# A change to a kernel

A Trainium2 kernel in raw Bass. Each change is traced through the code before it is run; then its result is given, and at the end why.

## The inputs

From the reference program:

~~~python
kernel_name = 'mk_lm_tower_d2_tok_ids256_r4_93718d'
~~~

The reference program's inputs, by name, type and shape:

~~~text
x: int32 [32, 512]
L0_tok_freq_bands: float32 [32]
L0_tok_w1: float32 [64, 128]
L0_tok_b1: float32 [128]
L0_tok_gamma: float32 [128]
L0_tok_beta: float32 [128]
L0_tok_w2: float32 [128, 64]
L0_tok_b2: float32 [64]
L0_attn_w_qkv: float32 [64, 192]
L0_attn_b_qkv: float32 [192]
L0_attn_w_proj: float32 [64, 64]
L0_attn_b_proj: float32 [64]
L0_ffn_router_w: float32 [8, 64]
L0_ffn_w1: float32 [8, 64, 64]
L0_ffn_b1: float32 [8, 64]
L0_ffn_w2: float32 [8, 64, 64]
L0_ffn_b2: float32 [8, 64]
L1_attn_Wqkv: float32 [64, 192]
L1_attn_bqkv: float32 [192]
L1_ffn_Wr: float32 [64, 8]
L1_ffn_br: float32 [8]
L1_ffn_W1: float32 [8, 64, 64]
L1_ffn_b1: float32 [8, 64]
L1_ffn_g1: float32 [8, 64]
L1_ffn_be1: float32 [8, 64]
L1_ffn_m1: float32 [8, 64]
L1_ffn_v1: float32 [8, 64]
L1_ffn_W2: float32 [8, 64, 64]
L1_ffn_b2: float32 [8, 64]
L1_ffn_g2: float32 [8, 64]
L1_ffn_be2: float32 [8, 64]
L1_ffn_m2: float32 [8, 64]
L1_ffn_v2: float32 [8, 64]
L1_ffn_Wo: float32 [8, 64, 64]
L1_ffn_bo: float32 [8, 64]
~~~

## The kernel

This version passes the check below. Parts that the changes do not touch are left out, as marked.

~~~python
from contextlib import ExitStack
import numpy as np
import concourse.bass as bass
from concourse import mybir
F32 = mybir.dt.float32
F32R = mybir.dt.float32r
BF16 = mybir.dt.bfloat16
I32 = mybir.dt.int32
ALU = mybir.AluOpType
ACT = mybir.ActivationFunctionType
AX = mybir.AxisListType.X
NB, T, D = 32, 512, 64
NP = NB // 2
HID = 2 * D
NF = D // 2
NE = 8
EP = NE // 2
NH, DH = 8, 8
KW, DIL = 31, 2
TG = T // DIL
QT = 32
NT = TG // QT
WIN = 64
LN_EPS = 1e-5
BN_EPS = 1e-3
NEG = -1.0e30
ALPHA = 0.99
# ... lines 28 to 34 stand in the diff
for _name, _n in CONST_PARTS:
    CONST_AT[_name] = (_at, _n)
    _at += _n
CONST_COLS = _at
FIRST_CONST = CONST_AT["center"][0]
def constants():
    c = {}
    c["ident"] = np.eye(128)
    block = np.kron(np.eye(2), np.full((D, D), 1.0 / D))
    c["center"] = np.eye(128) - block
    c["mean64"] = block
    c["mean128"] = np.full((128, 128), 1.0 / HID)
    t = np.arange(T)[:, None] * np.arange(NF)[None, :] % T * (2 * np.pi / T)
    dft = np.concatenate([np.cos(t), -np.sin(t)], 1)
    c["dft"] = dft.reshape(4, 128, 2 * NF).transpose(1, 0, 2).reshape(128, -1)
    step = np.float32(2.0 * np.pi / T)
# ... lines 51 to 58 stand in the diff
            p = half * 128 + r
            first = min(max(p - KW // 2, 0), TG - KW) - window_start(p // QT)
            mask[half, r, first:first + KW] = 0.0
    c["winmask"] = mask.transpose(1, 0, 2).reshape(128, -1)
    c["headmask"] = np.kron(np.ones((2, 1)), np.kron(np.eye(NH), np.ones((DH, 1))))
    v = np.zeros((128, 18))
    v[:WIN, 0:8] = v[WIN:2 * WIN, 8:16] = 1.0
    v[:WIN, 16] = v[WIN:2 * WIN, 17] = 1.0
    c["vmask"] = v
    c["rank"] = np.broadcast_to(np.arange(NE, 0, -1), (128, NE))
    pick = np.zeros((128, 2, EP, 128))
    for b in range(2):
        for part in range(2):
            for e in range(NE):
                pick[(b * 2 + part) * NE + e, b, e // 2, (e % 2) * 64:(e % 2) * 64 + 64] = 1.0
    c["pick"] = pick.reshape(128, -1)
    return np.ascontiguousarray(np.concatenate([c[n] for n, _ in CONST_PARTS], 1).astype(np.float32))
class Buffers:
    pass
def allocate(nc, ctx):
    s = Buffers()
    def sb(name, shape, dt=F32):
        return ctx.enter_context(nc.sbuf_tensor(name, shape, dt))
    s.const = sb("const", [128, CONST_COLS])
    s.h = sb("h", [128, NP, T])
    s.z = sb("z", [128, NB, T])
    s.pick = sb("pick_r", [128, 2, EP, 128], F32R)
    s.winmask = sb("winmask_b", [128, 2, NH, WIN], BF16)
    s.ident_b = sb("ident_b", [128, 128], BF16)
    s.shift = sb("shift_r", [128, T], F32R)
    s.w1s = sb("tok_w1s", [128, HID])
    s.phase = sb("tok_phase", [128, NB])
    s.tok_bias = sb("tok_bias", [128, NB])
    s.tok_w2 = sb("tok_w2", [128, D])
    s.a0_qkh = sb("a0_qkh", [128, 128], F32R)
    s.a0_qkl = sb("a0_qkl", [128, 128], F32R)
    s.a0_wv = sb("a0_wv", [128, 128])
    s.a0_wp = sb("a0_wp", [128, 128])
    s.moe_wr = sb("moe_wr", [128, 128])
    s.moe_w1h = sb("moe_w1h", [128, EP, 128], F32R)
    s.moe_w1l = sb("moe_w1l", [128, EP, 128], F32R)
    s.moe_w2 = sb("moe_w2", [128, EP, D])
    s.moe_b2h = sb("moe_b2h", [128, 128], F32R)
    s.moe_b2l = sb("moe_b2l", [128, 128], F32R)
    s.a1_qkh = sb("a1_qkh", [128, 2, 128], F32R)
    s.a1_qkl = sb("a1_qkl", [128, 2, 128], F32R)
    s.a1_wv = sb("a1_wv", [128, 128])
    s.a1_bv = sb("a1_bv", [128, 2, D])
    s.f1_wr = sb("f1_wr", [128, 128])
    s.f1_br = sb("f1_br", [128, NE])
    s.f1_w1h = sb("f1_w1h", [128, EP, 128], F32R)
    s.f1_w1l = sb("f1_w1l", [128, EP, 128], F32R)
    s.f1_w2 = sb("f1_w2", [128, EP, 128])
    s.f1_wo = sb("f1_wo", [128, EP, D])
    s.f1_wdup = sb("f1_wdup", [128, EP, 2, D])
    s.f1_w = s.z[:, NP:NP + EP, :]
# ... lines 115 to 121 stand in the diff
        n = int(np.prod(shape))
        at += n
        return s.raw[:, at - n:at]
    s.raw_moe_w1, s.raw_f1_w1, s.raw_moe_b2, s.raw_a1_qk = part(NE, D), part(NE, D), part(128), part(2, 2, D)
    s.raw_bo, s.raw_a0_qk = part(EP, D), part(2 * D)
    s.bn_var, s.bn_scale, s.bn_shift = [part(2, EP).rearrange("p (k e) -> p k e", k=2) for _ in range(3)]
    s.loaded = ctx.enter_context(nc.semaphore("loaded"))
    s.bn_ready = ctx.enter_context(nc.semaphore("bn_ready"))
    s.eps = sb("eps", [128, 1])
    s.one = sb("one", [128, 1])
    s.cols = sb("cols", [128, 64])
    return s
COLS = {n: i for i, n in enumerate([
    "gamma", "beta", "tok_b2", "a0_bq", "a0_bk", "a0_bv", "a0_bp", "a1_bq", "a1_bk", "freq"])}
for _k, _n in enumerate(["moe_b1", "f1_b1", "f1_g1", "f1_be1", "f1_m1", "f1_v1", "f1_b2", "f1_g2", "f1_be2", "f1_m2", "f1_v2"]):
    COLS[_n] = 12 + EP * _k
def const(s, name, rows=128):
    at, n = CONST_AT[name]
    return s.const[0:rows, at:at + n]
def col(s, name, k=0):
    return s.cols[:, COLS[name] + k:COLS[name] + k + 1]
def cols4(s, name):
    return s.cols[:, COLS[name]:COLS[name] + EP]
def column(ap):
    return ap.rearrange("(p a) -> p a", a=1)
def later_loads(s, a):
    experts = lambda t, e: t.rearrange("p (e d) -> p e d", e=e)
    loads = []
    for e2 in range(2):
        n = 64 * e2
        hf = slice(n, n + 64)
        for name, src in [("tok_b2", a["L0_tok_b2"]), ("a0_bq", a["L0_attn_b_qkv"][0:D]), ("a0_bk", a["L0_attn_b_qkv"][D:2 * D]),
                          ("a0_bv", a["L0_attn_b_qkv"][2 * D:3 * D]), ("a0_bp", a["L0_attn_b_proj"]), ("a1_bq", a["L1_attn_bqkv"][0:D]),
                          ("a1_bk", a["L1_attn_bqkv"][D:2 * D])]:
            loads.append((s.cols[hf, COLS[name]:COLS[name] + 1], column(src)))
        for name, key in [("f1_v1", "L1_ffn_v1"), ("f1_v2", "L1_ffn_v2"), ("moe_b1", "L0_ffn_b1"), ("f1_b1", "L1_ffn_b1"), ("f1_g1", "L1_ffn_g1"),
                          ("f1_be1", "L1_ffn_be1"), ("f1_m1", "L1_ffn_m1"), ("f1_b2", "L1_ffn_b2"), ("f1_g2", "L1_ffn_g2"),
                          ("f1_be2", "L1_ffn_be2"), ("f1_m2", "L1_ffn_m2")]:
            loads.append((s.cols[hf, COLS[name]:COLS[name] + EP], a[key].rearrange("(p two) h -> two h p", two=2)[e2]))
        loads.append((s.raw_a0_qk[hf, :], a["L0_attn_w_qkv"][:, 0:2 * D]))
        loads.append((s.a0_wv[hf, hf], a["L0_attn_w_qkv"][:, 2 * D:3 * D]))
        loads.append((s.a0_wp[hf, hf], a["L0_attn_w_proj"]))
        loads.append((s.moe_wr[hf, NE * e2:NE * e2 + NE], a["L0_ffn_router_w"].rearrange("e d -> d e")))
        loads.append((experts(s.raw_moe_w1[hf, :], NE), a["L0_ffn_w1"].rearrange("e d h -> d e h")))
        loads.append((experts(s.raw_f1_w1[hf, :], NE), a["L1_ffn_W1"].rearrange("e d h -> d e h")))
        loads.append((s.a1_wv[hf, hf], a["L1_attn_Wqkv"][:, 2 * D:3 * D]))
        loads.append((s.f1_wr[hf, 0:NE], a["L1_ffn_Wr"]))
        qk = s.raw_a1_qk[hf, :].rearrange("p (n c e) -> p n c e", n=2, c=2)
        for c in range(2):
            loads.append((qk[:, :, c, :], a["L1_attn_Wqkv"][:, 0:2 * D].rearrange("d (n e) -> d n e", n=2)))
# ... lines 172 to 174 left out
        loads.append((experts(s.raw_bo[n:n + 1, :], EP), a["L1_ffn_bo"].rearrange("(p two) d -> two p d", two=2)[e2:e2 + 1]))
        for part in range(2):
            r = (e2 * 2 + part) * NE
            loads.append((s.raw_moe_b2[r:r + NE, hf], a["L0_ffn_b2"]))
        loads.append((s.a1_bv[:, e2, :], a["L1_attn_bqkv"][2 * D:3 * D].partition_broadcast(128)))
    loads.append((s.f1_br[:], a["L1_ffn_br"].partition_broadcast(128)))
    return loads
def prepare(nc, s, a):
    with ExitStack() as ctx:
        def sb(name, shape, dt=F32):
            return ctx.enter_context(nc.sbuf_tensor(name, shape, dt))
        def sem(name):
            return ctx.enter_context(nc.semaphore(name))
        x_in = sb("x_in", [NB, T], I32)
        signal = sb("signal", [NB, T])
# ... lines 190 to 192 left out
        power = sb("power", [NB, NF])
# ... lines 194 to 200 left out
        ps = [ctx.enter_context(nc.psum_tensor(f"prep_ps{n}", [128, 512], F32)) for n in range(5)]
# ... lines 202 to 208 left out
        w1_loads += [(s.w1s[32 * n:32 * n + 32, :], w1[NF:D, :]) for n in range(4)]
        w1_loads += [(s.cols[0:NF, COLS["freq"]:COLS["freq"] + 1], column(a["L0_tok_freq_bands"]))]
        others = [(s.const[:, FIRST_CONST:], a["const"][:, FIRST_CONST:]), (col(s, "gamma"), column(a["L0_tok_gamma"])),
                  (col(s, "beta"), column(a["L0_tok_beta"])), (s.tok_w2[:], a["L0_tok_w2"])]
        cleared = [s.cols, s.a0_wv, s.a0_wp, s.moe_wr, s.a1_wv, s.f1_wr, s.f1_w2, s.raw]
# ... lines 214 to 225 left out
        def _(sc):
            sc.dma_start(s.const[:, 0:FIRST_CONST], a["const"][:, 0:FIRST_CONST]).then_inc(const_loaded, 16)
# ... lines 228 to 234 left out
            nc.scalar.activation(mag[:], power[:], ACT.Sqrt).then_inc(act, 1)
        @block.tensor
        def _(te):
            te.wait_ge(const_loaded, 16)
            te.wait_ge(dve, SIGNAL)
            for c in range(4):
                nc.tensor.transpose(ps[0][:, c * NB:(c + 1) * NB], signal[:, c * 128:(c + 1) * 128],
                                    const(s, "ident", NB)[:, 0:NB]).then_inc(pe, 1)
# ... lines 243 to 248 left out
            nc.tensor.transpose(ps[2][:, 0:NB], sincos[:].rearrange("p a b -> p (a b)"),
                                const(s, "ident", NB)[:, 0:NB]).then_inc(pe, 1)
            nc.tensor.transpose(ps[3][0:NF, 0:NB], mag[:], const(s, "ident", NB)[:, 0:NB]).then_inc(pe, 1)
# ... lines 252 to 340 left out
def done(n):
    return n + (1 + CREDITS)
def give_credits(eng, *semaphores):
    for sem in semaphores:
        eng.sem_inc(sem, CREDITS)
def row(t, n):
    return t[:, bass.ds(n, 1), :].rearrange("p a b -> p (a b)")
# ... lines 348 to 352 left out
    def of(self, size):
        return self.turn * (self.unroll // size) + self.offset // size
def staggered(eng, count, unroll, *stages):
    most = max(lead for lead, _ in stages)
    for n in range(-most, 0):
        for lead, stage in stages:
            if n + lead >= 0:
                stage(Step(0, n + lead, unroll))
    last = max(1, -(-most // unroll))
    turns = count // unroll - last
    with eng.Fori(0, turns) as turn:
        for k in range(unroll):
            for lead, stage in stages:
                stage(Step(turn, k + lead, unroll))
    for k in range(last * unroll):
        for lead, stage in stages:
            if k + lead < last * unroll:
                stage(Step(turns, k + lead, unroll))
# ... lines 371 to 373 left out
def spectral_norm(nc, s, a):
    with ExitStack() as ctx:
        def sb(name, shape, dt=F32):
            return [ctx.enter_context(nc.sbuf_tensor(f"sn_{name}{k}", shape, dt)) for k in range(4)]
        def ps(name):
            return [ctx.enter_context(nc.psum_tensor(f"sn_{name}{k}", [128, T], F32)) for k in range(4)]
        def sem(name):
            return ctx.enter_context(nc.semaphore("sn_" + name))
# ... lines 382 to 388 left out
        def _(pool):
            give_credits(pool, s_wh)
            def weights(at):
# ... lines 392 to 395 left out
                nc.gpsimd.tensor_tensor(wh[k][:], s.w1s[:], phase.broadcast_to([128, HID]), ALU.mult).then_inc(s_wh, 1)
            staggered(nc.gpsimd, NB, 4, (0, weights))
            pool.wait_ge(s.loaded, 16 * len(loads))
            nc.gpsimd.tensor_scalar(s.bn_var[:, 0, :], cols4(s, "f1_v1"), BN_EPS, None, ALU.add).then_inc(s.bn_ready, 1)
            nc.gpsimd.tensor_scalar(s.bn_var[:, 1, :], cols4(s, "f1_v2"), BN_EPS, None, ALU.add).then_inc(s.bn_ready, 1)
# ... lines 401 to 405 left out
        def _(te):
# ... lines 407 to 413 left out
            def variance(at):
# ... lines 415 to 417 left out
                nc.tensor.matmul(var[k][:], const(s, "mean128"), sq[k][:], start=True, stop=True).then_inc(s_var, 1)
            staggered(nc.tensor, NB, 4, (2, variance), (4, hidden))
        @block.scalar
        def _(sc):
# ... lines 422 to 433 left out
            def root(at):
# ... lines 435 to 437 left out
                nc.scalar.activation(rstd[k][:], ln[k][:], ACT.Exp, scale=-0.5).then_inc(s_rstd, 1)
# ... lines 439 to 442 left out
            nc.scalar.activation(s.bn_scale, s.bn_scale, ACT.Exp, scale=-0.5).then_inc(s.bn_ready, 1)
        @block.vector
        def _(ve):
            give_credits(ve, s_z, s_wl)
            def low(at):
# ... lines 448 to 450 left out
                nc.vector.scalar_tensor_tensor(out=wl[k][:], in0=s.w1s[:], scalar=s.phase[:, bass.ds(n, 1)], in1=wh[k][:].bitcast(F32),
                                               op0=ALU.mult, op1=ALU.subtract).then_inc(s_wl, 1)
            def normalise(at):
                n, k = at.n, at.k
                ve.wait_ge(s_rstd, done(n))
                nc.vector.scalar_tensor_tensor(out=row(s.z, n), in0=hid[k][:], scalar=s.tok_bias[:, bass.ds(n, 1)],
                                               in1=rstd[k][:], op0=ALU.add, op1=ALU.mult).then_inc(s_z, 1)
            staggered(nc.vector, NB, 4, (4, low), (0, normalise))
def tokenizer_output(nc, s):
    with ExitStack() as ctx:
# ... lines 461 to 463 left out
        s_g, s_y, s_h, s_derived, s_last, s_scaled = [ctx.enter_context(nc.semaphore("to_" + x)) for x in ("g", "y", "h", "derived", "last", "scaled")]
# ... lines 465 to 482 left out
        def _(te):
            give_credits(te, s_y)
            def product(at):
                te.wait_ge(s_g, done(at.n))
                te.wait_ge(s_h, done(at.n - 4))
# ... lines 488 to 492 left out
            nc.tensor.matmul(p_scale[:], const(s, "mean128"), s.feat[:], start=True, stop=True).then_inc(s_last, 1)
        @block.vector
        def _(ve):
            give_credits(ve, s_h)
            def bias(at):
                ve.wait_ge(s_y, done(at.n))
                nc.vector.tensor_scalar(row(s.h, at.n), y[at.k][:], col(s, "tok_b2"), None, ALU.add).then_inc(s_h, 1)
# ... lines 500 to 507 left out
def layer_norm(nc, s, tag, features=False):
    with ExitStack() as ctx:
        def sb(name):
            return [ctx.enter_context(nc.sbuf_tensor(f"{tag}_{name}{k}", [128, T], F32)) for k in range(4)]
        sq, ln, rstd = sb("sq"), sb("ln"), sb("rstd")
        cen, var = [[ctx.enter_context(nc.psum_tensor(f"{tag}_{x}{k}", [128, T], F32)) for k in range(4)] for x in ("cen", "var")]
        s_cen, s_sq, s_var, s_ln, s_rstd, s_z, s_feat = [ctx.enter_context(nc.semaphore(f"{tag}_s_{x}"))
# ... lines 515 to 517 left out
        def _(te):
            give_credits(te, s_cen, s_var)
            def centre(at):
                te.wait_ge(s_z, done(at.n - 4))
                nc.tensor.matmul(cen[at.k][:], const(s, "center"), row(s.h, at.n), start=True, stop=True).then_inc(s_cen, 1)
            def variance(at):
                te.wait_ge(s_sq, done(at.n))
                te.wait_ge(s_ln, done(at.n - 4))
                nc.tensor.matmul(var[at.k][:], const(s, "mean64"), sq[at.k][:], start=True, stop=True).then_inc(s_var, 1)
            staggered(nc.tensor, NP, 4, (2, variance), (4, centre))
        @block.scalar
        def _(sc):
# ... lines 530 to 539 left out
            def root(at):
                sc.wait_ge(s_ln, done(at.n))
                sc.wait_ge(s_z, done(at.n - 4))
                nc.scalar.activation(rstd[at.k][:], ln[at.k][:], ACT.Exp, scale=-0.5).then_inc(s_rstd, 1)
            staggered(nc.scalar, NP, 4, (0, root), (1, logarithm), (3, squares))
        @block.vector
        def _(ve):
            give_credits(ve, s_z)
            def normalise(at):
                ve.wait_ge(s_rstd, done(at.n))
                nc.vector.tensor_tensor(row(s.z, at.n), cen[at.k][:], rstd[at.k][:], ALU.mult).then_inc(s_z, 1)
            staggered(nc.vector, NP, 4, (0, normalise))
        @block.gpsimd
        def _(pool):
            if features:
                give_credits(pool, s_feat)
                def add(at):
                    pool.wait_ge(s_z, done(at.n))
                    pool.wait_ge(s_feat, done(at.n - 1))
                    nc.gpsimd.tensor_tensor(s.feat[:], s.feat[:], row(s.z, at.n), ALU.add).then_inc(s_feat, 1)
# ... lines 560 to 565 left out
def neighbourhood_attention(nc, s):
    with ExitStack() as ctx:
        def sb(name, shape, dt=F32, n=2):
            return [ctx.enter_context(nc.sbuf_tensor(f"na_{name}{k}", shape, dt)) for k in range(n)]
        def ps(name, n=1):
            return [ctx.enter_context(nc.psum_tensor(f"na_{name}{k}", [128, 512], F32)) for k in range(n)]
        def sem(name):
            return ctx.enter_context(nc.semaphore("na_" + name))
# ... lines 574 to 584 left out
        p_s, p_t, p_o, p_prep, p_out = ps("ps", 2), ps("pt", 2), ps("po", 2), ps("pprep")[0], ps("pout")[0]
        p_ot = p_out
        s_zt, s_high, s_low, s_prep, s_prepd, s_k, s_score, s_max, s_diff, s_e, s_et, s_etd, s_o, s_rden, s_on, s_ot, s_otd, s_out, s_h, s_zero = [
            sem(x) for x in ("zt", "high", "low", "prep", "prepd", "k", "score", "max", "diff", "e", "et", "etd", "o", "rden", "on", "ot", "otd", "out", "h", "zero")]
# ... lines 589 to 596 left out
        def _(pool):
            give_credits(pool, s_zt, s_high)
            def copy(at):
                if at.k % 8 == 0:
                    i = at.of(8)
                    pool.wait_ge(s_prep, done(product(i - 2, PREP - 1)))
                    stack_high(nc, s, zs[at.k // 8], row(s.z, i)).then_inc(s_high, 1)
                    pool_copy(nc, s, zt[at.k // 8][:], row(s.z, i)).then_inc(s_zt, 1)
            staggered(nc.gpsimd, 8 * NP, 16, (0, copy))
        @block.tensor
        def _(te):
            give_credits(te, s_prep, s_score, s_et, s_o, s_ot, s_out)
            def prepare_pair(at):
# ... lines 610 to 613 left out
                if part == 0:
                    te.wait_ge(s_low, done(i))
                if part == 2:
                    te.wait_ge(s_zt, done(i))
                te.wait_ge(s_prepd, done(product(i, part) - 1))
                bank = p_prep
# ... lines 620 to 630 left out
            def scores(at):
                par, half, b = group(at)
                te.wait_ge(s_diff, done(at.n - 2))
                if at.k % 8 == 0:
                    te.wait_ge(s_k, done(at.of(8)))
                bank = p_s[at.k % 2]
# ... lines 637 to 650 left out
            def values(at):
# ... lines 652 to 658 left out
                mm.then_inc(s_o, 1)
            def turn(at):
                if at.k % 2 == 1:
                    te.wait_ge(s_on, done(at.n))
                    te.wait_ge(s_otd, done(at.of(2) - 1))
                    if at.k % 8 == 1:
                        te.wait_ge(s_h, done(at.of(8) - 1))
                    nc.tensor.transpose(p_ot[:, 0:128], on[at.k // 2 % 2][:].rearrange("p a b -> p (a b)"), const(s, "ident")).then_inc(s_ot, 1)
# ... lines 667 to 673 left out
        def _(sc):
# ... lines 675 to 677 left out
            def fetch_prepared(at):
# ... lines 679 to 681 left out
                bank = p_prep
                sc.wait_ge(s_prep, done(product(i, part)))
                if part < 2:
                    if part == 0:
                        sc.wait_ge(s_k, done(i - 2))
# ... lines 687 to 692 left out
                else:
                    if part == 2:
                        sc.wait_ge(s_o, done(i * 8 - 9))
# ... lines 696 to 702 left out
            def exponential(at):
                sc.wait_ge(s_diff, done(at.n))
                sc.wait_ge(s_et, done(at.n - 2))
                nc.scalar.activation(e[at.k % 2][:], diff[at.k % 2][:], ACT.Exp, scale=float(DH) ** -0.5).then_inc(s_e, 1)
            def fetch(at):
                sc.wait_ge(s_et, done(at.n))
                sc.wait_ge(s_o, done(at.n - 2))
                nc.scalar.activation(et[at.k % 2][0:2 * WIN, :, :].rearrange("p a b -> p (a b)"), p_t[at.k % 2][0:2 * WIN, :], ACT.Copy).then_inc(s_etd, 1)
            def fetch_output(at):
                if at.k % 2 == 1:
# ... lines 713 to 716 left out
                    nc.scalar.activation(ot[at.k // 8][:, par, half * 128:half * 128 + 128], p_ot[:, 0:128], ACT.Copy).then_inc(s_otd, 1)
            staggered(nc.scalar, 8 * NP, 16, (7, exponential), (5, fetch), (1, fetch_output), (15, fetch_prepared))
        @block.vector
        def _(ve):
# ... lines 721 to 726 left out
                nc.vector.tensor_tensor(sums, sums, const(s, "vmask")[:, 16:18].unsqueeze(1).broadcast_to([128, 2 * NT * NH, 2]), ALU.add)\
                    .then_inc(s_zero, 1)
            def low(at):
                if at.k % 8 == 0:
                    i = at.of(8)
                    ve.wait_ge(s_high, done(i))
                    stack_low(nc, zs[at.k // 8], row(s.z, i), 0)
                    stack_low(nc, zs[at.k // 8], row(s.z, i), 1).then_inc(s_low, 1)
            def keys_by_head(at):
                part, i, b = at.k % 8, at.of(8), at.k // 8
                if 3 <= part < 6:
# ... lines 738 to 741 left out
                        ins = nc.vector.tensor_scalar(kblk[b][:, h, :, :], kk[b][:], const(s, "headmask")[:, h:h + 1], None, ALU.mult)
                    if part == 5:
                        ins.then_inc(s_k, 1)
            def maximum(at):
                ve.wait_ge(s_score, done(at.n))
                sc_ = p_s[at.k % 2][:, 0:NH * WIN].rearrange("p (h w) -> p h w", h=NH)
                nc.vector.tensor_reduce(rowmax[at.k % 2][:], sc_, AX, ALU.max).then_inc(s_max, 1)
                ve.wait_ge(s_max, done(at.n))
                ve.wait_ge(s_e, done(at.n - 2))
                nc.vector.tensor_tensor(diff[at.k % 2][:].rearrange("p (h w) -> p h w", h=NH), sc_,
                                        rowmax[at.k % 2][:].unsqueeze(2).broadcast_to([128, NH, WIN]), ALU.subtract).then_inc(s_diff, 1)
            def normalise(at):
                _, _, b = group(at)
                ve.wait_ge(s_o, done(at.n))
# ... lines 756 to 759 left out
                nc.vector.tensor_tensor(on[at.k // 2 % 2][:, b, :].rearrange("p (c h d) -> p c h d", c=NH // 2, h=2),
                                        o[:, :, 0:16].rearrange("p c (h d) -> p c h d", h=2),
                                        rden[at.k % 2][:].unsqueeze(3).broadcast_to([128, NH // 2, 2, DH]), ALU.mult).then_inc(s_on, 1)
            def residual(at):
                if at.k % 8 == 7:
                    i = at.of(8)
                    ve.wait_ge(s_out, done(i))
                    h = row(s.h, i).rearrange("p (t two) -> p two t", two=2)
                    nc.vector.scalar_tensor_tensor(out=h, in0=p_out[:].rearrange("p (two t) -> p two t", two=2), scalar=col(s, "a0_bp"),
                                                   in1=h, op0=ALU.add, op1=ALU.add).then_inc(s_h, 1)
            staggered(nc.vector, 8 * NP, 16, (16, low), (8, maximum), (15, keys_by_head), (3, normalise), (1, residual))
def mixture_of_experts(nc, s):
    with ExitStack() as ctx:
        def sb(name, shape, dt=F32, n=2):
            return [ctx.enter_context(nc.sbuf_tensor(f"me_{name}{k}", shape, dt)) for k in range(n)]
        def ps(name, n=2):
            return [ctx.enter_context(nc.psum_tensor(f"me_{name}{k}", [128, T], F32)) for k in range(n)]
# ... lines 777 to 781 left out
        high, first_of, second_of, top, gap, w_best, w_next = [
            sb(x, [128, groups] + ([NE] if x == "high" else []), F32R if x == "high" else F32, n=1)[0]
# ... lines 784 to 788 left out
        s_zr, s_rl, s_lt, s_rt, s_route, s_gap, s_tanh, s_ctin = [ctx.enter_context(nc.semaphore("me_" + x)) for x in (
            "zr", "rl", "lt", "rt", "route", "gap", "tanh", "s_ctin")]
        ROUTE = 20
        s_zero, s_high, s_low, s_hz, s_t, s_ct, s_w1, s_c, s_g, s_gw, s_w2, s_h = [
            ctx.enter_context(nc.semaphore("me_" + x)) for x in ("zero", "high", "low", "hz", "t", "ct", "w1", "c", "g", "gw", "w2", "h")]
        block = ctx.enter_context(nc.Block())
        def where(at):
            return at.k % 8 // EP, at.k % EP
        @block.gpsimd
        def _(pool):
# ... lines 799 to 807 left out
            def prepare(at):
                if at.k % 8 == 0:
                    i, k = at.of(8), at.k // 8
                    pool.wait_ge(s_w1, done(at.n - 9))
                    stack_high(nc, s, zs[k], row(s.z, i)).then_inc(s_high, 1)
                    nc.gpsimd.tensor_tensor(row(s.h, i), row(s.h, i), row(s.z, i), ALU.add).then_inc(s_hz, 1)
            staggered(nc.gpsimd, 8 * NP, 16, (24, router), (0, prepare))
        @block.tensor
        def _(te):
# ... lines 817 to 839 left out
            def first(at):
                b, ep = where(at)
                if at.k % 8 == 0:
                    te.wait_ge(s_low, done(at.of(8)))
# ... lines 844 to 853 left out
            def bias(at):
                if at.k % 8 == 0:
                    te.wait_ge(s_h, done(at.of(8) - 2))
# ... lines 857 to 866 left out
        def _(sc):
            give_credits(sc, s_ct, s_g, s_lt, s_tanh)
            def router(at):
                c = at.of(16)
                if at.k == 1:
                    sc.wait_ge(s_rl, done(c))
                    sc.wait_ge(s_rt, done(c - 1))
                    nc.scalar.activation(logits_t[0:64, :], p_r[0:64, :], ACT.Copy).then_inc(s_lt, 1)
                if at.k == 10:
                    sc.wait_ge(s_gap, done(c))
                    nc.scalar.activation(gap[:], gap[:], ACT.Tanh, scale=0.5).then_inc(s_tanh, 1)
            def gelu(at):
                _, ep = where(at)
# ... lines 880 to 882 left out
            def fetch(at):
                if at.k % 8 == 0:
# ... lines 885 to 887 left out
                    nc.scalar.activation(ct[at.k // 8][0:4 * NE, :], p_t[0:4 * NE, :], ACT.Copy).then_inc(s_ct, 1)
            sc.wait_ge(s_zero, 3)
            staggered(nc.scalar, 8 * NP, 16, (3, gelu), (5, fetch), (24, router))
        @block.vector
        def _(ve):
            give_credits(ve, s_low, s_gw, s_h, s_gap, s_ctin)
            ve.sem_inc(s_route, ROUTE * CREDITS)
            v = nc.vector
            def wide(x):
                return x[:].unsqueeze(2).broadcast_to([128, groups, NE])
            def router(at):
# ... lines 899 to 904 left out
                rank = const(s, "rank").unsqueeze(1).broadcast_to([128, groups, NE])
                parts = ct_in[:].rearrange("p i c (b n) -> p (i c b) n", b=2)
                if at.k == 3:
                    ve.wait_ge(s_rt, done(c))
                    linked(v.tensor_copy(logits[:].rearrange("p (j c b) e -> p c j (b e)", j=2, c=4),
                                         p_r[:].rearrange("p (c j n) -> p c j n", c=4, j=4)[:, :, 0:2, 0:2 * NE]))
# ... lines 911 to 915 left out
                if at.k == 5:
                    link(4)
                    linked(v.tensor_tensor(best[:], best[:], rank, ALU.mult))
                    link(5)
                    linked(v.tensor_reduce(top[:], best[:], AX, ALU.max))
                if at.k == 6:
# ... lines 922 to 924 left out
                    linked(v.scalar_tensor_tensor(out=masked[:], in0=best[:], scalar=-3.0e38, in1=logits[:], op0=ALU.mult, op1=ALU.add))
# ... lines 926 to 932 left out
                if at.k == 10:
                    link(10)
                    linked(v.tensor_tensor(picked[:], picked[:], rank, ALU.mult))
                    link(11)
                    linked(v.tensor_reduce(top[:], picked[:], AX, ALU.max))
                if at.k == 11:
# ... lines 939 to 941 left out
                    linked(v.tensor_scalar(w_best[:], gap[:], 0.5, 0.5, ALU.mult, ALU.add))
                if at.k == 12:
                    link(14)
                    linked(v.tensor_scalar(w_next[:], gap[:], -0.5, 0.5, ALU.mult, ALU.add))
                    link(15)
                    linked(v.tensor_tensor(best[:], best[:], wide(w_best), ALU.mult))
                if at.k == 13:
                    link(16)
                    linked(v.tensor_tensor(picked[:], picked[:], wide(w_next), ALU.mult))
                    link(17)
                    linked(v.tensor_tensor(weights[:], best[:], picked[:], ALU.add))
                if at.k == 14:
                    link(18)
                    linked(v.tensor_copy(high[:], weights[:]))
                    link(19)
                    ve.wait_ge(s_t, done(c * 2 - 1))
                    linked(v.tensor_copy(parts[:, :, 0:NE], high[:].bitcast(F32)))
                if at.k == 15:
                    link(20)
                    linked(v.tensor_tensor(parts[:, :, NE:2 * NE], weights[:], high[:].bitcast(F32), ALU.subtract))
                    link(21)
                    ve.sem_inc(s_ctin, 1)
            def low(at):
                if at.k % 8 == 0:
                    i = at.of(8)
                    ve.wait_ge(s_high, done(i))
                    stack_low(nc, zs[at.k // 8], row(s.z, i), 0)
                    stack_low(nc, zs[at.k // 8], row(s.z, i), 1).then_inc(s_low, 1)
            def weigh(at):
                ve.wait_ge(s_g, done(at.n))
                ve.wait_ge(s_c, done(at.n))
                ve.wait_ge(s_w2, done(at.n - 4))
                nc.vector.tensor_tensor(gw[at.k % 4][:], p_c[at.k % 2][:], g[at.k % 4][:], ALU.mult).then_inc(s_gw, 1)
            def residual(at):
                if at.k % 8 == 7:
                    i = at.of(8)
                    ve.wait_ge(s_w2, done(at.n))
                    ve.wait_ge(s_hz, done(i))
                    nc.vector.tensor_tensor(row(s.h, i), p_y[at.k // 8][:], row(s.h, i), ALU.add).then_inc(s_h, 1)
            staggered(nc.vector, 8 * NP, 16, (2, weigh), (0, residual), (8, low), (24, router))
def decayed_attention(nc, s):
    with ExitStack() as ctx:
        def sb(name, shape, dt=F32, n=4):
            return [ctx.enter_context(nc.sbuf_tensor(f"da_{name}{k}", shape, dt)) for k in range(n)]
        def ps(name, n=1):
            return [ctx.enter_context(nc.psum_tensor(f"da_{name}{k}", [128, T], F32)) for k in range(n)]
        zt = sb("zt", [128, T])
# ... lines 989 to 1005 stand in the diff
                    pool.wait_ge(s_v, done(i - 4))
# ... lines 1007 to 1013 stand in the diff
            def queries_keys(at):
                te.wait_ge(s_low, done(at.n))
                z = zs[at.k // 2][:, at.k % 2, :]
                te.wait_ge(s_ql, done(at.n - 1))
                nc.tensor.matmul(p_q[:], s.a1_qkh[:, 0, :], z, start=True, stop=False)
                nc.tensor.matmul(p_q[:], s.a1_qkl[:, 0, :], z, start=False, stop=True).then_inc(s_q, 1)
                te.wait_ge(s_kl, done(at.n - 1))
                nc.tensor.matmul(p_k[:], s.a1_qkh[:, 1, :], z, start=True, stop=False)
                nc.tensor.matmul(p_k[:], s.a1_qkl[:, 1, :], z, start=False, stop=True).then_inc(s_k, 1)
            def values(at):
                if at.k % 2 == 0:
                    i = at.of(2)
                    te.wait_ge(s_zt, done(i))
                    te.wait_ge(s_vt, done(i - 1))
                    for c in range(4):
                        mm = nc.tensor.matmul(p_v[:, c * 128:c * 128 + 128], zt[at.k // 2][:, c * 128:c * 128 + 128], s.a1_wv[:], start=True, stop=True)
# ... lines 1030 to 1036 stand in the diff
                    mm = nc.tensor.matmul(bank[j], keys, ql[at.k % 4][:, 128 * j:], start=False, stop=True, skip_group_check=True)
                    if j != 2:
# ... lines 1039 to 1048 stand in the diff
                mm.then_inc(s_o, 1)
# ... lines 1050 to 1066 stand in the diff
            def split(at):
                up = slice(64, 128)
                ve.wait_ge(s_qh, done(at.n))
                nc.vector.scalar_tensor_tensor(out=ql[at.k % 4][:], in0=p_q[:], scalar=col(s, "a1_bq"), in1=qh[at.k % 4][:].bitcast(F32),
                                               op0=ALU.add, op1=ALU.subtract).then_inc(s_ql, 1)
                ve.wait_ge(s_kh, done(at.n))
                nc.vector.scalar_tensor_tensor(out=kk[at.k % 4][up, :], in0=p_k[up, :], scalar=s.cols[up, COLS["a1_bk"]:COLS["a1_bk"] + 1],
                                               in1=kk[at.k % 4][up, :].bitcast(F32), op0=ALU.add, op1=ALU.subtract).then_inc(s_kl, 1)
            def values(at):
                if at.k % 2 == 0:
                    ve.wait_ge(s_v, done(at.of(2)))
                    ve.wait_ge(s_o, done(at.n - 7))
                    nc.vector.tensor_tensor(vt[at.k // 2], p_v[:].rearrange("p (c n) -> p c n", c=4),
                                            s.a1_bv[:].rearrange("p a b -> p (a b)").unsqueeze(1).broadcast_to([128, 4, 128]), ALU.add).then_inc(s_vt, 1)
            def decay(at):
# ... lines 1082 to 1093 stand in the diff
        def sb(name, shape):
            return ctx.enter_context(nc.sbuf_tensor("sr_" + name, shape, F32))
        logits, w = sb("logits", [128, 4, NE]), sb("w", [128, 4, NE])
        top, total = sb("top", [128, 4]), sb("total", [128, 4])
        wide_w = sb("wide", [128, 4, NE, D])
        ps = [ctx.enter_context(nc.psum_tensor(f"sr_p{k}", [128, 4, 128], F32)) for k in range(6)]
        s_p, s_v, s_a = [ctx.enter_context(nc.semaphore("sr_" + x)) for x in ("pe", "dve", "act")]
        block = ctx.enter_context(nc.Block())
        @block.tensor
        def _(te):
            for c in range(4):
                nc.tensor.matmul(ps[0][:, c, :], s.feat[:, c * 128:c * 128 + 128], s.f1_wr[:], start=True, stop=True).then_inc(s_p, 1)
            te.wait_ge(s_v, 8)
            for ep in range(EP):
                for c in range(4):
                    nc.tensor.matmul(ps[1 + ep][:, c, :], wide_w[:, c, 2 * ep:2 * ep + 2, :].rearrange("p a b -> p (a b)"), const(s, "ident"),
                                     start=True, stop=True).then_inc(s_p, 1)
            for ep in range(EP):
                te.wait_ge(s_a, ep + 2)
                nc.tensor.matmul(ps[5][:].rearrange("p a b -> p (a b)"), s.f1_wdup[:, ep, :, :].rearrange("p a b -> p (a b)"), s.f1_w[:, ep, :],
                                 start=(ep == 0), stop=(ep == EP - 1)).then_inc(s_p, 1)
        @block.scalar
        def _(sc):
            sc.preload_act_table_set("natural_log_exp_and_others")
            sc.wait_ge(s_v, 4)
            nc.scalar.activation(w[:], logits[:], ACT.Exp).then_inc(s_a, 1)
            for ep in range(EP):
                sc.wait_ge(s_p, 4 + 4 * (ep + 1))
                nc.scalar.activation(s.f1_w[:, ep, :], ps[1 + ep][:].rearrange("p a b -> p (a b)"), ACT.Copy).then_inc(s_a, 1)
            sc.wait_ge(s_p, 24)
            nc.scalar.activation(s.f1_r, ps[5][:].rearrange("p a b -> p (a b)"), ACT.Copy).then_inc(s_a, 1)
        @block.vector
        def _(ve):
            n = [0]
            def step(ins):
                ins.then_inc(s_v, 1)
                n[0] += 1
                ve.wait_ge(s_v, n[0])
            def wide(t):
                return t[:].unsqueeze(2).broadcast_to([128, 4, NE])
            v = nc.vector
            ve.wait_ge(s_p, 4)
            step(v.tensor_scalar(logits[:], ps[0][:, :, 0:NE], 1.0 / NB, None, ALU.mult))
            step(v.tensor_tensor(logits[:], logits[:], s.f1_br[:].unsqueeze(1).broadcast_to([128, 4, NE]), ALU.add))
# ... lines 1138 to 1140 left out
            step(v.tensor_reduce(total[:], w[:], AX, ALU.add))
            step(v.reciprocal(total[:], total[:]))
            step(v.tensor_tensor(w[:], w[:], wide(total), ALU.mult))
            step(v.tensor_copy(wide_w[:].rearrange("p a b c -> p (a b) c"), w[:].rearrange("p a b -> p (a b)").unsqueeze(2).broadcast_to([128, 4 * NE, D])))
def soft_experts(nc, s, out):
    with ExitStack() as ctx:
        def sb(name, shape, dt=F32, n=2):
            return [ctx.enter_context(nc.sbuf_tensor(f"se_{name}{k}", shape, dt)) for k in range(n)]
        def ps(name, n=2):
            return [ctx.enter_context(nc.psum_tensor(f"se_{name}{k}", [128, T], F32)) for k in range(n)]
        zs = sb("zs", [128, 2, T], F32R)
        w2h, w2l = [sb("w2" + x, [128, EP, 128], F32R, n=1)[0] for x in "hl"]
        a1, a1h, a1l = sb("a1", [128, T]), sb("a1h", [128, T], F32R, n=4), sb("a1l", [128, T], F32R, n=4)
        a2 = sb("a2", [128, T], n=4)
        res, rows = sb("res", [128, T]), sb("rows", [128, 2, 4, D])
        p_1, p_2, p_y, p_t = ps("p1"), ps("p2"), ps("py"), ps("pt", 1)[0]
        s_high, s_low, s_hr, s_split, s_w1, s_a1, s_a1h, s_a1l, s_w2, s_a2, s_wo, s_res, s_t, s_rows, *s_out = [
            ctx.enter_context(nc.semaphore("se_" + x)) for x in ("high", "low", "hr", "split", "w1", "s_a1", "s_a1h", "s_a1l", "w2", "s_a2", "wo", "s_res", "t", "s_rows", "out0", "out1")]
        block = ctx.enter_context(nc.Block())
        def where(at):
            return at.k % 8 // EP, at.k % EP
        @block.gpsimd
        def _(pool):
            give_credits(pool, s_high, s_hr)
# ... lines 1165 to 1167 left out
            def prepare(at):
                if at.k % 8 == 0:
                    i, k = at.of(8), at.k // 8
                    pool.wait_ge(s_w1, done(at.n - 9))
                    stack_high(nc, s, zs[k], row(s.z, i)).then_inc(s_high, 1)
                    nc.gpsimd.tensor_tensor(row(s.h, i), row(s.h, i), s.f1_r, ALU.add).then_inc(s_hr, 1)
            staggered(nc.gpsimd, 8 * NP, 16, (0, prepare))
        @block.tensor
        def _(te):
            give_credits(te, s_w1, s_w2, s_wo, s_t)
            te.wait_ge(s_split, 2)
            def first(at):
                b, ep = where(at)
                if at.k % 8 == 0:
                    te.wait_ge(s_low, done(at.of(8)))
# ... lines 1183 to 1186 left out
            def second(at):
                _, ep = where(at)
# ... lines 1189 to 1193 left out
            def third(at):
                b, ep = where(at)
                te.wait_ge(s_a2, done(at.n))
                if at.k % 8 == 0:
                    te.wait_ge(s_res, done(at.of(8) - 2))
                nc.tensor.matmul(p_y[at.k // 8][64 * b:64 * b + 64, :], s.f1_wo[:, ep, :], a2[at.k % 4][:], start=(ep == 0), stop=(ep == EP - 1),
                                 skip_group_check=True).then_inc(s_wo, 1)
            def turn(at):
                if at.k % 8 == 7:
                    i = at.of(8)
                    te.wait_ge(s_res, done(i))
                    te.wait_ge(s_rows, done(i - 1))
                    for c in range(4):
                        mm = nc.tensor.transpose(p_t[:, c * 128:c * 128 + 128], res[at.k // 8][:, c::4], const(s, "ident"))
                    mm.then_inc(s_t, 1)
            staggered(nc.tensor, 8 * NP, 16, (8, first), (5, second), (3, third), (1, turn))
        @block.scalar
        def _(sc):
            give_credits(sc, s_a1, s_a1h, s_rows)
            def relu(at):
                _, ep = where(at)
# ... lines 1215 to 1217 left out
                scale, shift = col(s, "f1_g1", ep), col(s, "f1_be1", ep)
                nc.scalar.activation(a1[at.k % 2][:], p_1[at.k % 2][:], ACT.Relu, scale=scale, bias=shift).then_inc(s_a1, 1)
                nc.scalar.activation(a1h[at.k % 4][:], p_1[at.k % 2][:], ACT.Relu, scale=scale, bias=shift).then_inc(s_a1h, 1)
            def fetch(at):
                if at.k % 8 == 7:
# ... lines 1223 to 1225 left out
                    nc.scalar.activation(rows[at.k // 8][:].rearrange("p b t c -> p t b c"), p_t[:].rearrange("p (t b c) -> p t b c", t=4, b=2),
                                         ACT.Copy).then_inc(s_rows, 1)
            staggered(nc.scalar, 8 * NP, 16, (7, relu), (0, fetch))
        @block.vector
        def _(ve):
            give_credits(ve, s_low, s_a1l, s_a2, s_res)
            def low(at):
                if at.k % 8 == 0:
                    i = at.of(8)
                    ve.wait_ge(s_high, done(i))
                    stack_low(nc, zs[at.k // 8], row(s.z, i), 0)
                    stack_low(nc, zs[at.k // 8], row(s.z, i), 1).then_inc(s_low, 1)
# ... lines 1238 to 1242 left out
            def weigh(at):
# ... lines 1244 to 1246 left out
                nc.vector.scalar_tensor_tensor(out=a2[at.k % 4][:], in0=p_2[at.k % 2][:], scalar=col(s, "f1_be2", ep), in1=s.f1_w[:, ep, :],
                                               op0=ALU.max, op1=ALU.mult).then_inc(s_a2, 1)
            def residual(at):
                if at.k % 8 == 7:
                    i = at.of(8)
                    ve.wait_ge(s_wo, done(at.n))
                    ve.wait_ge(s_hr, done(i))
                    ve.wait_ge(s_t, done(i - 2))
                    nc.vector.tensor_tensor(res[at.k // 8][:], p_y[at.k // 8][:], row(s.h, i), ALU.add).then_inc(s_res, 1)
# ... lines 1256 to 1300 left out
~~~

## The check

Each version is built for the chip and then run in the instruction-level simulator with its race detector on. The run must end, and the outputs must be finite and agree with the reference within bounds. A version can fail by a data race, a semaphore race, a deadlock, NaN or inf, wrong values, a read of memory that it has not written, or a refusal by the build. The simulator fills memory that was never written with NaN and refuses most reads of bytes that still belong to an earlier tile.

## Change 1, to the kernel above

~~~diff
--- before.py
+++ after.py
@@ -28,7 +28,7 @@
 def window_start(t):
     return min(max(t * QT - KW // 2, 0), TG - WIN)
 CONST_PARTS = [("ident", 128), ("dft", 4 * 2 * NF), ("shift", T), ("center", 128), ("mean64", 128), ("mean128", 128),
-               ("decay", T), ("winmask", 2 * WIN), ("headmask", NH), ("vmask", 18), ("rank", NE),
+               ("grow", T // 128), ("decay_in", 128), ("decay", T), ("winmask", 2 * WIN), ("headmask", NH), ("vmask", 18), ("rank", NE),
                ("pick", 2 * EP * 128)]
 CONST_AT = {}
 _at = 0
@@ -51,8 +51,11 @@
     shift = (step * np.arange(T, dtype=np.float32)[None, :]) * np.arange(NF, dtype=np.float32)[:, None]
     shift = shift.astype(np.float64)
     c["shift"] = np.concatenate([np.cos(shift), np.sin(shift)] * 2, 0)
-    k, q = np.arange(128)[:, None], np.arange(T)[None, :]
-    c["decay"] = np.where(q >= k, np.power(float(np.float32(ALPHA)), np.maximum(q - k, 0)), 0.0) / np.sqrt(D)
+    alpha = float(np.float32(ALPHA))
+    k, q = np.arange(128)[:, None], np.arange(128)[None, :]
+    c["grow"] = np.power(alpha, -(k + 128.0 * np.arange(T // 128)[None, :]))
+    c["decay_in"] = np.where(q >= k, np.power(alpha, -1.0 * k), 0.0)
+    c["decay"] = np.broadcast_to(np.power(alpha, np.arange(T)) / np.sqrt(D), (128, T))
     mask = np.full((2, 128, WIN), NEG)
     for half in range(2):
         for r in range(128):
@@ -115,7 +118,7 @@
     s.f1_r = s.z[:, NP + EP, :]
     s.feat = sb("feat", [128, T])
     s.bn_diag = s.feat[:].rearrange("p (e n) -> p e n", e=EP)
-    s.raw = sb("raw", [128, 2048])
+    s.raw = sb("raw", [128, 2 * NE * D + 128 + 4 * D + EP * D + 2 * D + 3 * 2 * EP])
     at = 0
     def part(*shape):
         nonlocal at
@@ -989,17 +992,19 @@
         zs = sb("zs", [128, 2, T], F32R)
         qh, ql, kk = sb("qh", [128, T], F32R), sb("ql", [128, T], F32R), sb("k", [128, T], F32R)
         vt = [s.z[:, NP + k, :].rearrange("p (c n) -> p c n", c=4) for k in range(4)]
+        res = sb("res", [128, T], n=2)
+        grow = [float(np.float64(np.float32(ALPHA)) ** (-128 * j)) for j in range(4)]
         width = [T - 128 * j for j in range(4)]
         free = s.z[:, NP + 4:NP + 10, :].rearrange("p a b -> p (a b)")
         sm = [[free[:, 3 * T * k + sum(width[:j]):3 * T * k + sum(width[:j + 1])] for j in range(4)] for k in range(2)]
         p_q, p_k, p_v, p_s, p_o = ps("pq")[0], ps("pk")[0], ps("pv")[0], ps("ps", 3), ps("po", 2)
         bank = [p_s[0][:, 0:width[0]], p_s[1][:, 0:width[1]], p_s[2][:, 0:width[2]], p_s[2][:, width[2]:width[2] + width[3]]]
-        s_zt, s_high, s_low, s_q, s_k, s_ql, s_kh, s_kl, s_v, s_vt, s_s, s_sm, s_o, s_h, s_qh = [
-            ctx.enter_context(nc.semaphore("da_" + x)) for x in ("s_zt", "high", "low", "q", "k", "ql", "kh", "kl", "v", "s_vt", "s", "sm", "o", "h", "s_qh")]
+        s_zt, s_high, s_low, s_q, s_k, s_ql, s_kh, s_kl, s_v, s_vt, s_s, s_sm, s_far, s_o, s_res, s_h, s_qh = [
+            ctx.enter_context(nc.semaphore("da_" + x)) for x in ("s_zt", "high", "low", "q", "k", "ql", "kh", "kl", "v", "s_vt", "s", "sm", "far", "o", "s_res", "h", "s_qh")]
         block = ctx.enter_context(nc.Block())
         @block.gpsimd
         def _(pool):
-            give_credits(pool, s_zt, s_high)
+            give_credits(pool, s_zt, s_high, s_h)
             def prepare(at):
                 i = at.of(2)
                 if at.k % 2 == 0:
@@ -1007,7 +1012,12 @@
                     pool.wait_ge(s_k, done(at.n - 7))
                     pool_copy(nc, s, zt[at.k // 2][:], row(s.z, i)).then_inc(s_zt, 1)
                     stack_high(nc, s, zs[at.k // 2], row(s.z, i)).then_inc(s_high, 1)
-            staggered(nc.gpsimd, NB, 8, (0, prepare))
+            def residual(at):
+                if at.k % 2 == 1:
+                    i = at.of(2)
+                    pool.wait_ge(s_res, done(i))
+                    nc.gpsimd.tensor_tensor(row(s.h, i), row(s.h, i), res[at.k // 2 % 2][:], ALU.add).then_inc(s_h, 1)
+            staggered(nc.gpsimd, NB, 8, (6, prepare), (0, residual))
         @block.tensor
         def _(te):
             give_credits(te, s_q, s_k, s_v, s_s, s_o)
@@ -1030,7 +1040,7 @@
                     mm.then_inc(s_v, 1)
             def scores(at):
                 te.wait_ge(s_kl, done(at.n))
-                te.wait_ge(s_sm, done(4 * at.n - 1))
+                te.wait_ge(s_far, done(3 * at.n - 1))
                 for j in range(4):
                     keys = kk[at.k % 4][:, 128 * j:128 * j + 128]
                     nc.tensor.matmul(bank[j], keys, qh[at.k % 4][:, 128 * j:], start=True, stop=False, skip_group_check=True)
@@ -1039,10 +1049,10 @@
                         mm.then_inc(s_s, 1)
             def outputs(at):
                 b = at.k % 2
-                te.wait_ge(s_sm, done(4 * at.n + 3))
+                te.wait_ge(s_far, done(3 * at.n + 2))
                 if b == 0:
                     te.wait_ge(s_vt, done(at.of(2)))
-                    te.wait_ge(s_h, done(at.of(2) - 2))
+                    te.wait_ge(s_res, done(at.of(2) - 2))
                 for j in range(4):
                     mm = nc.tensor.matmul(p_o[at.k // 2 % 2][64 * b:64 * b + 64, 128 * j:], vt[at.k // 2][:, j, 64 * b:64 * b + 64], sm[at.k % 2][j],
                                           start=(j == 0), stop=(j == 3), skip_group_check=True)
@@ -1050,17 +1060,22 @@
             staggered(nc.tensor, NB, 8, (1, outputs), (3, scores), (6, queries_keys), (6, values))
         @block.scalar
         def _(sc):
-            give_credits(sc, s_qh, s_kh)
+            give_credits(sc, s_qh, s_kh, s_far)
+            def far_keys(at):
+                sc.wait_ge(s_o, done(at.n - 2))
+                for j in range(3):
+                    sc.wait_ge(s_sm, done(4 * at.n + (0, 1, 3)[j]))
+                    nc.scalar.activation(sm[at.k % 2][j][:, 128:], bank[j][:, 128:], ACT.Copy, scale=const(s, "grow")[:, j:j + 1]).then_inc(s_far, 1)
             def high(at):
                 sc.wait_ge(s_q, done(at.n))
                 sc.wait_ge(s_s, done(3 * at.n - 10))
                 nc.scalar.activation(qh[at.k % 4][:], p_q[:], ACT.Identity, bias=col(s, "a1_bq")).then_inc(s_qh, 1)
                 sc.wait_ge(s_k, done(at.n))
                 nc.scalar.activation(kk[at.k % 4][:], p_k[:], ACT.Identity, bias=col(s, "a1_bk")).then_inc(s_kh, 1)
-            staggered(nc.scalar, NB, 8, (5, high))
+            staggered(nc.scalar, NB, 8, (2, far_keys), (5, high))
         @block.vector
         def _(ve):
-            give_credits(ve, s_low, s_ql, s_kl, s_vt, s_sm, s_h)
+            give_credits(ve, s_low, s_ql, s_kl, s_vt, s_sm, s_res)
             def low(at):
                 ve.wait_ge(s_high, done(at.of(2)))
                 stack_low(nc, zs[at.k // 2], row(s.z, at.of(2)), at.k % 2).then_inc(s_low, 1)
@@ -1082,12 +1097,13 @@
                 ve.wait_ge(s_o, done(at.n - 2))
                 for j in range(4):
                     ve.wait_ge(s_s, done(3 * at.n + min(j, 2)))
-                    nc.vector.tensor_tensor(sm[at.k % 2][j], bank[j], const(s, "decay")[:, 0:width[j]], ALU.mult).then_inc(s_sm, 1)
+                    nc.vector.scalar_tensor_tensor(out=sm[at.k % 2][j][:, 0:128], in0=bank[j][:, 0:128], scalar=grow[j], in1=const(s, "decay_in"),
+                                                   op0=ALU.mult, op1=ALU.mult).then_inc(s_sm, 1)
             def residual(at):
                 if at.k % 2 == 1:
                     ve.wait_ge(s_o, done(at.n))
-                    h = row(s.h, at.of(2))
-                    nc.vector.tensor_tensor(h, p_o[at.k // 2 % 2][:], h, ALU.add).then_inc(s_h, 1)
+                    ve.wait_ge(s_h, done(at.of(2) - 2))
+                    nc.vector.tensor_tensor(res[at.k // 2 % 2][:], p_o[at.k // 2 % 2][:], const(s, "decay"), ALU.mult).then_inc(s_res, 1)
             staggered(nc.vector, NB, 8, (2, decay), (5, split), (7, low), (5, values), (0, residual))
 def soft_router(nc, s):
     with ExitStack() as ctx:
~~~

### Trace

Step 1. The diff, in order.
- `CONST_PARTS`: adds "grow" (4 columns) and "decay_in" (128) before "decay".
- `constants()`: fills grow[k,j] = α^-(k+128j), decay_in = α^-k where q >= k, and decay = α^q/√D broadcast over rows.
- `s.raw`: width changes from 2048 to a formula.
- `decayed_attention` buffers: new `res` (2 × [128,512] F32), the Python list `grow`, and semaphores `s_far` and `s_res`.
- gpsimd: credits `s_h`; prepare goes from lead 0 to lead 6; new `residual` at lead 0.
- tensor: scores and outputs wait on `s_far`; p_o reuse waits on `s_res`.
- scalar: new `far_keys` at lead 2, credits `s_far`.
- vector: decay writes only the first 128 columns of each sm[j]; residual writes `res` and increments `s_res`; credits `s_res` instead of `s_h`.

Step 2. Constants. FIRST_CONST is the start of "center", and "grow" follows "mean128". So the new columns lie in `s.const[:, FIRST_CONST:]`, which the `others` list loads. The names match between CONST_PARTS and `c[...]`. grow is [128,4], decay_in [128,128], decay [128,512], as declared.

Step 3. `s.raw` width. The parts sum to 512 + 512 + 128 + 256 + 256 + 128 + 3·8 = 1816. The formula gives 1024 + 128 + 256 + 256 + 128 + 24 = 1816, an exact fit. In space, const grows 528 bytes, raw shrinks 928, and `res` adds 4096 per partition. The whole total cannot be formed from the printed lines.

Step 4. Arithmetic. For key k of block j and query q = 128j + c, the diagonal part gets grow[j]·α^-k = α^-(128j+k), masked by c >= k. The far part gets const grow column j, the same factor, and needs no mask since c >= 128 > k. The residual multiplies by α^q/√D. The product is α^(q-key)/√D, as before. The largest factor, α^-511, is about 170. The values hold.

Step 5. Score banks. Could scalar and vector read one PSUM bank at once? The Trainium skill's PSUM page counts even read against read in one bank and quadrant as a collision. far_keys waits for `s_sm` at 4n + (0, 1, 3)[j]. For j=2 it waits for vector's j=3, because bank[2] and bank[3] share p_s[2]. While scalar reads p_s[0], vector reads p_s[1] or p_s[2]. The next scores wait `done(3 * at.n - 1)`, which is all three far reads of n-1, each behind its vector reads. Block 3 has width 128, so it has no far part. This closes on `(0, 1, 3)[j]`.

Step 6. sm and p_o. Both writers of sm wait `s_o` done(n-2), and they write disjoint columns. outputs waits `done(3 * at.n + 2)`, which covers the third far copy and, through it, all four `s_sm`. p_o[i%2] is rewritten after `s_res` done(i-2), which follows vector's only read of it. `res` is rewritten after `s_h` done(i-2), which follows the pool's read. Data ordering is sound.

Step 7. Operands. The pool's add reads `s.h` and `res`, all SBUF. The scalar engine takes a [128,1] pointer scale and a PSUM input. The vector op has one PSUM input (bank[j]), one SBUF input and an immediate. The vector residual has p_o from PSUM and decay from SBUF. None breaks a stated rule.

Step 8. Queue order. The pool now has a stage that waits on vector's last stage, placed in the same queue as the stage that feeds vector. Does every engine still advance?
`staggered` runs, for each n, the stages in the order given, with stage index n + lead. The pool has (6, prepare), (0, residual). Its prologue, n = -6..-1, runs prepare(0)..prepare(5), where the even ones act: i = 0, 1, 2. Then:
- n=0: prepare(6), i=3; residual(0) does nothing.
- n=1: prepare(7) does nothing; residual(1) executes `pool.wait_ge(s_res, done(0))`.
- n=2: prepare(8), i=4, the fifth `s_high` increment.

So before the residual(1) wait is met, `s_high` holds CREDITS + 4.

Step 9. Vector: `(2, decay), (5, split), (7, low), (5, values), (0, residual)`. At n=0 it runs decay(2), split(5), low(7) and values(5); residual(0) does nothing. low(7) needs i = 7//2 = 3, which is present. At n=1 it runs decay(3), split(6), then low(8), which executes `ve.wait_ge(s_high, done(at.of(2)))`. Here `of(2)` = 0·4 + 8//2 = 4, so it waits for CREDITS + 5. Only after that come values(6) and residual(1), whose tensor_tensor is the first `s_res` increment.

Step 10. The cycle is now set out. Vector stands at low(8) for the fifth `s_high`. The pool would supply it in prepare(8), which stands behind residual(1) in its queue. residual(1) waits for the first `s_res`, which only vector's residual(1) gives, and that stands behind low(8).
Could credits relieve it? `give_credits` adds CREDITS to each and `done` adds the same number, so the offset cancels. Could another instruction increment `s_high` or `s_res`? In this function `stack_high` in prepare and vector's residual are the only printed incrementers. Could at.k's parity shift things? Offset 7 is odd and offset 8 even under any reduction modulo 8. Nothing breaks the cycle.

Step 11. Comparison with the earlier ordering. Before, prepare was the pool's only stage, so the pool ran ahead under `s_v` done(i-4) and `s_k` done(n-7). For prepare(8) these mean i=0 and n=1, both reached early. The new lead of 6 is less than low's 7 on vector, and that gap binds at even index 8.

Step 12. Other new waits. Scalar at step n runs far_keys(n+2), then high(n+5); tensor runs outputs(n+1), scores(n+3), queries_keys(n+6). far_keys(n+2) needs scores(n+2), issued by tensor at its step n-1, and vector's decay(n+2). Neither forms a cycle of its own.

Step 13. Forecast. Constants, arithmetic, bank sharing and buffer reuse trace as sound. The pool and vector queues lock against each other at n=1 of the first loop turn on every schedule, with `s_high` one short at low(8) and `s_res` never incremented. The run is expected to stop in `decayed_attention` without ending, before any output is compared.

Verdict before the run: it deadlocks (chance of passing: 3 in 100).

### Result

The version deadlocked.

~~~text
DeadlockException: Deadlock detected!
simulate(): machine quiescent with 22 timeline(s) still parked — deadlock:
  Core 0: PL waits for DVE, DVE waits for PL.
  The program has branches, so an instruction said to be still to come may never run.
  Core 0: PL is stuck at I-8730 (FusedRegOps, just before kernel.py:1019): da_s_res (Sem199) is 16 a
~~~

## Trying a fix

Step 10 found it: PL and DVE wait for each other, PL on `da_s_res` (Sem199), shown as 16 where the line is cut, likely the credits alone. The repair must put `prepare(8)` ahead of `residual(1)` in the pool's queue; lead 7, matching vector's `low`, does that.

~~~diff
--- before.py
+++ after.py
@@ -1018,5 +1018,5 @@
                     pool.wait_ge(s_res, done(i))
                     nc.gpsimd.tensor_tensor(row(s.h, i), row(s.h, i), res[at.k // 2 % 2][:], ALU.add).then_inc(s_h, 1)
-            staggered(nc.gpsimd, NB, 8, (6, prepare), (0, residual))
+            staggered(nc.gpsimd, NB, 8, (7, prepare), (0, residual))
         @block.tensor
         def _(te):
~~~

At odd n the pool now runs `prepare(n + 7)` before `residual(n)`, so vector's `low(n + 7)` has its `s_high` before `s_res` is asked for. That prepare waits for `s_k` done(n) and `s_v` done((n - 1) / 2), issued by tensor steps earlier, so no new cycle forms. Buffers and the tail of one unroll stay as they were. The remaining risk is a value or race fault that the early stop hid; it looks small. Chance of passing: 90 in 100.

The patched version passed the check.

The run confirms that lead 7 breaks the cycle and that no other fault stops the simulator run; the patched version was not run on a chip. The patch cures the fault and gives up no part of the change. "The repair must put `prepare(8)` ahead" is too strong: lead 6 for vector's `low` would put vector's `residual(1)` ahead of `low(8)`, an untested second place.

## Why change 1 failed

The deciding rule is in the code: `staggered` lays each engine's stages into one queue in order, and a wait holds everything behind it, including the increment that the other engine needs. In the earlier kernel prepare was the pool's only stage, so no `s_res` wait stood before its `s_high` increments.

A chip would hang too: the Trainium skill's hang page lists unsatisfiable semaphore waits as a cause.

The trace in hindsight. The forecast was right. Steps 8 to 10 decided it, and the run bears them out. Step 3 leaves the full space total open because lines are left out; reaching the simulator shows that this version was built. The bank, buffer and arithmetic findings of steps 4 to 7 fit the patched version, which passed and differs from the failing one only in the lead of prepare.

To carry over. When a stage that waits on another engine is added to a queue that also feeds that engine, compare the feeder's lead with the consumer's lead, and the order of the stages within a step. Walk both queues until the first such wait, counting the increments issued before it.
